# Order of two- and three-tile batch chunks in the pipelined embedding and tower kernel

A Trainium2 kernel in raw Bass, reviewed for correctness before it was run.

## The reference

~~~python
import numpy as np
import jax
import jax.numpy as jnp
def _softmax(x, axis=-1):
    return jax.nn.softmax(x, axis=axis)
def _gelu(x):
    return jax.nn.gelu(x, approximate=True)
def _silu(x):
    return jax.nn.silu(x)
def _sigmoid(x):
    return jax.nn.sigmoid(x)
def _layernorm(x, axis=-1, eps=1e-05):
    m = jnp.mean(x, axis=axis, keepdims=True)
    v = jnp.var(x, axis=axis, keepdims=True)
    return (x - m) / jnp.sqrt(v + eps)
def _scatter_add(tgt, idx, src, axis=0):
    return tgt.at[idx].add(src)
def _segment_sum(src, seg, n):
    return jax.ops.segment_sum(src, seg, n)
kernel_name = 'mk_dlrm_tower_d1_rec_r8_c82fa5'
def setup_inputs(seed: int=0):
    np.random.seed(seed)
    _w = jnp.asarray
    def _rec_inputs():
        import jax
        import jax.numpy as jnp
        _tk = jax.random.key(seed)
        dense_ctx = jax.random.normal(jax.random.fold_in(_tk, 190), (2048, 16), jnp.float32)
        ids = jnp.stack([jax.random.randint(jax.random.fold_in(_tk, 200 + f), (2048,), 0, v, jnp.int32) for f, v in enumerate([1000, 125000, 1250, 1250, 1250, 125000, 1000, 12500, 1250, 12500, 1000, 12500, 1000, 12500, 1000, 125000, 12500, 1000, 12500, 1250, 1250, 1250, 1000, 1000, 1000, 12500, 12500, 1000, 1250, 1000, 1250, 1000])], axis=1)
        tbl_0 = 0.05 * jax.random.normal(jax.random.fold_in(_tk, 500 + 0), (1000, 64), jnp.float32)
        tbl_1 = 0.05 * jax.random.normal(jax.random.fold_in(_tk, 500 + 1), (125000, 64), jnp.float32)
        tbl_2 = 0.05 * jax.random.normal(jax.random.fold_in(_tk, 500 + 2), (1250, 64), jnp.float32)
        tbl_3 = 0.05 * jax.random.normal(jax.random.fold_in(_tk, 500 + 3), (1250, 64), jnp.float32)
        tbl_4 = 0.05 * jax.random.normal(jax.random.fold_in(_tk, 500 + 4), (1250, 64), jnp.float32)
        tbl_5 = 0.05 * jax.random.normal(jax.random.fold_in(_tk, 500 + 5), (125000, 64), jnp.float32)
        tbl_6 = 0.05 * jax.random.normal(jax.random.fold_in(_tk, 500 + 6), (1000, 64), jnp.float32)
        tbl_7 = 0.05 * jax.random.normal(jax.random.fold_in(_tk, 500 + 7), (12500, 64), jnp.float32)
        tbl_8 = 0.05 * jax.random.normal(jax.random.fold_in(_tk, 500 + 8), (1250, 64), jnp.float32)
        tbl_9 = 0.05 * jax.random.normal(jax.random.fold_in(_tk, 500 + 9), (12500, 64), jnp.float32)
        tbl_10 = 0.05 * jax.random.normal(jax.random.fold_in(_tk, 500 + 10), (1000, 64), jnp.float32)
        tbl_11 = 0.05 * jax.random.normal(jax.random.fold_in(_tk, 500 + 11), (12500, 64), jnp.float32)
        tbl_12 = 0.05 * jax.random.normal(jax.random.fold_in(_tk, 500 + 12), (1000, 64), jnp.float32)
        tbl_13 = 0.05 * jax.random.normal(jax.random.fold_in(_tk, 500 + 13), (12500, 64), jnp.float32)
        tbl_14 = 0.05 * jax.random.normal(jax.random.fold_in(_tk, 500 + 14), (1000, 64), jnp.float32)
        tbl_15 = 0.05 * jax.random.normal(jax.random.fold_in(_tk, 500 + 15), (125000, 64), jnp.float32)
        tbl_16 = 0.05 * jax.random.normal(jax.random.fold_in(_tk, 500 + 16), (12500, 64), jnp.float32)
        tbl_17 = 0.05 * jax.random.normal(jax.random.fold_in(_tk, 500 + 17), (1000, 64), jnp.float32)
        tbl_18 = 0.05 * jax.random.normal(jax.random.fold_in(_tk, 500 + 18), (12500, 64), jnp.float32)
        tbl_19 = 0.05 * jax.random.normal(jax.random.fold_in(_tk, 500 + 19), (1250, 64), jnp.float32)
        tbl_20 = 0.05 * jax.random.normal(jax.random.fold_in(_tk, 500 + 20), (1250, 64), jnp.float32)
        tbl_21 = 0.05 * jax.random.normal(jax.random.fold_in(_tk, 500 + 21), (1250, 64), jnp.float32)
        tbl_22 = 0.05 * jax.random.normal(jax.random.fold_in(_tk, 500 + 22), (1000, 64), jnp.float32)
        tbl_23 = 0.05 * jax.random.normal(jax.random.fold_in(_tk, 500 + 23), (1000, 64), jnp.float32)
        tbl_24 = 0.05 * jax.random.normal(jax.random.fold_in(_tk, 500 + 24), (1000, 64), jnp.float32)
        tbl_25 = 0.05 * jax.random.normal(jax.random.fold_in(_tk, 500 + 25), (12500, 64), jnp.float32)
        tbl_26 = 0.05 * jax.random.normal(jax.random.fold_in(_tk, 500 + 26), (12500, 64), jnp.float32)
        tbl_27 = 0.05 * jax.random.normal(jax.random.fold_in(_tk, 500 + 27), (1000, 64), jnp.float32)
        tbl_28 = 0.05 * jax.random.normal(jax.random.fold_in(_tk, 500 + 28), (1250, 64), jnp.float32)
        tbl_29 = 0.05 * jax.random.normal(jax.random.fold_in(_tk, 500 + 29), (1000, 64), jnp.float32)
        tbl_30 = 0.05 * jax.random.normal(jax.random.fold_in(_tk, 500 + 30), (1250, 64), jnp.float32)
        tbl_31 = 0.05 * jax.random.normal(jax.random.fold_in(_tk, 500 + 31), (1000, 64), jnp.float32)
        _rk = jax.random.fold_in(_tk, 7)
        W_top1 = 0.0441942 * jax.random.normal(jax.random.fold_in(_tk, 801), (512, 512), jnp.float32)
        W_top2 = 0.0441942 * jax.random.normal(jax.random.fold_in(_tk, 802), (512, 256), jnp.float32)
        W_top3 = 0.0625 * jax.random.normal(jax.random.fold_in(_tk, 803), (256, 1), jnp.float32)
        b_top1 = jnp.zeros((512,), jnp.float32)
        b_top2 = jnp.zeros((256,), jnp.float32)
        return (dense_ctx, ids, tbl_0, tbl_1, tbl_2, tbl_3, tbl_4, tbl_5, tbl_6, tbl_7, tbl_8, tbl_9, tbl_10, tbl_11, tbl_12, tbl_13, tbl_14, tbl_15, tbl_16, tbl_17, tbl_18, tbl_19, tbl_20, tbl_21, tbl_22, tbl_23, tbl_24, tbl_25, tbl_26, tbl_27, tbl_28, tbl_29, tbl_30, tbl_31, W_top1, b_top1, W_top2, b_top2, W_top3)
    dense_ctx, ids, tbl_0, tbl_1, tbl_2, tbl_3, tbl_4, tbl_5, tbl_6, tbl_7, tbl_8, tbl_9, tbl_10, tbl_11, tbl_12, tbl_13, tbl_14, tbl_15, tbl_16, tbl_17, tbl_18, tbl_19, tbl_20, tbl_21, tbl_22, tbl_23, tbl_24, tbl_25, tbl_26, tbl_27, tbl_28, tbl_29, tbl_30, tbl_31, W_top1, b_top1, W_top2, b_top2, W_top3 = _rec_inputs()
    def _L0_rec_setup():
        import jax, jax.numpy as jnp
        import numpy as np
        NUM_FIELDS = 32
        BATCH = 2048
        EMBED_DIM = 64
        _pairs = np.array([(i, j) for i in range(NUM_FIELDS - 1) for j in range(i + 1, NUM_FIELDS)], dtype=np.int32)
        ROW = jnp.asarray(_pairs[:, 0])
        COL = jnp.asarray(_pairs[:, 1])
        key = jax.random.key(seed)
        x = jax.random.normal(key, (BATCH, NUM_FIELDS, EMBED_DIM), dtype=jnp.float32)
        return {'x': x}
    _L0_rec_all = _L0_rec_setup()
    _L0_rec_in = {k: v for k, v in _L0_rec_all.items() if k in ()}
    del _L0_rec_all
    return {'dense_ctx': dense_ctx, 'ids': ids, 'tbl_0': tbl_0, 'tbl_1': tbl_1, 'tbl_2': tbl_2, 'tbl_3': tbl_3, 'tbl_4': tbl_4, 'tbl_5': tbl_5, 'tbl_6': tbl_6, 'tbl_7': tbl_7, 'tbl_8': tbl_8, 'tbl_9': tbl_9, 'tbl_10': tbl_10, 'tbl_11': tbl_11, 'tbl_12': tbl_12, 'tbl_13': tbl_13, 'tbl_14': tbl_14, 'tbl_15': tbl_15, 'tbl_16': tbl_16, 'tbl_17': tbl_17, 'tbl_18': tbl_18, 'tbl_19': tbl_19, 'tbl_20': tbl_20, 'tbl_21': tbl_21, 'tbl_22': tbl_22, 'tbl_23': tbl_23, 'tbl_24': tbl_24, 'tbl_25': tbl_25, 'tbl_26': tbl_26, 'tbl_27': tbl_27, 'tbl_28': tbl_28, 'tbl_29': tbl_29, 'tbl_30': tbl_30, 'tbl_31': tbl_31, 'W_top1': W_top1, 'b_top1': b_top1, 'W_top2': W_top2, 'b_top2': b_top2, 'W_top3': W_top3}
def reference(dense_ctx, ids, tbl_0, tbl_1, tbl_2, tbl_3, tbl_4, tbl_5, tbl_6, tbl_7, tbl_8, tbl_9, tbl_10, tbl_11, tbl_12, tbl_13, tbl_14, tbl_15, tbl_16, tbl_17, tbl_18, tbl_19, tbl_20, tbl_21, tbl_22, tbl_23, tbl_24, tbl_25, tbl_26, tbl_27, tbl_28, tbl_29, tbl_30, tbl_31, W_top1, b_top1, W_top2, b_top2, W_top3):
    import jax
    import jax.numpy as jnp
    def _L0_rec_ref(x):
        import jax, jax.numpy as jnp
        import numpy as np
        NUM_FIELDS = 32
        BATCH = 2048
        EMBED_DIM = 64
        _pairs = np.array([(i, j) for i in range(NUM_FIELDS - 1) for j in range(i + 1, NUM_FIELDS)], dtype=np.int32)
        ROW = jnp.asarray(_pairs[:, 0])
        COL = jnp.asarray(_pairs[:, 1])
        s = jnp.sum(x, axis=-1)
        return s[:, ROW] * s[:, COL]
    e = jnp.stack([tbl_0[ids[:, 0]], tbl_1[ids[:, 1]], tbl_2[ids[:, 2]], tbl_3[ids[:, 3]], tbl_4[ids[:, 4]], tbl_5[ids[:, 5]], tbl_6[ids[:, 6]], tbl_7[ids[:, 7]], tbl_8[ids[:, 8]], tbl_9[ids[:, 9]], tbl_10[ids[:, 10]], tbl_11[ids[:, 11]], tbl_12[ids[:, 12]], tbl_13[ids[:, 13]], tbl_14[ids[:, 14]], tbl_15[ids[:, 15]], tbl_16[ids[:, 16]], tbl_17[ids[:, 17]], tbl_18[ids[:, 18]], tbl_19[ids[:, 19]], tbl_20[ids[:, 20]], tbl_21[ids[:, 21]], tbl_22[ids[:, 22]], tbl_23[ids[:, 23]], tbl_24[ids[:, 24]], tbl_25[ids[:, 25]], tbl_26[ids[:, 26]], tbl_27[ids[:, 27]], tbl_28[ids[:, 28]], tbl_29[ids[:, 29]], tbl_30[ids[:, 30]], tbl_31[ids[:, 31]]], axis=1)
    z = _L0_rec_ref(e)
    z = z.reshape(z.shape[0], -1)
    h = jnp.concatenate([z, dense_ctx], axis=1)
    h = jnp.maximum(h @ W_top1 + b_top1, 0.0)
    h = jnp.maximum(h @ W_top2 + b_top2, 0.0)
    y = h @ W_top3
    return y
_drawn_inputs = setup_inputs
def setup_inputs(seed=0):
    import zlib
    import numpy as np
    out = dict(_drawn_inputs(seed))
    spreads = {'b_top1': (0.0, 0.1), 'b_top2': (0.0, 0.1)}
    factors = {}
    for name, (base, spread) in spreads.items():
        noise = np.random.default_rng([zlib.crc32(name.encode()), seed]).standard_normal(out[name].shape)
        drawn = base * np.exp(spread * noise) if base else spread * noise
        out[name] = jnp.asarray(drawn.astype(out[name].dtype))
    for name, factor in factors.items():
        out[name] = (out[name] * factor).astype(out[name].dtype)
    return out
~~~

## The kernel before

This version passed the check below.

~~~python
from contextlib import ExitStack
import concourse.bass as bass
from concourse import mybir
P = 128
BATCH = 2048
FIELDS = 32
EMBED = 64
DENSE = 16
PAIRS = FIELDS * (FIELDS - 1) // 2
H1 = 512
H2 = 256
TILES = BATCH // P
K1 = (PAIRS + DENSE) // P
K2 = H1 // P
K3 = H2 // P
HALF = FIELDS // 2
RING = HALF - 1
VOCAB = [1000, 125000, 1250, 1250, 1250, 125000, 1000, 12500, 1250, 12500, 1000, 12500, 1000, 12500, 1000, 125000,
         12500, 1000, 12500, 1250, 1250, 1250, 1000, 1000, 1000, 12500, 12500, 1000, 1250, 1000, 1250, 1000]
SLOTS = [f for v in (1000, 1250, 12500, 125000) for f in range(FIELDS) if VOCAB[f] == v]
CHUNK_TILES = [2, 2, 2, 3, 3, 2, 2]
CHUNK_SELECTED = [0, 0, 2, 3, 4, 4, 4]
CHUNKS = len(CHUNK_TILES)
FIRST_TILE = [sum(CHUNK_TILES[:c]) for c in range(CHUNKS)]
CT = max(CHUNK_TILES)
CHUNK = CT * P
A_SLOTS = VOCAB.count(1000)
B_SLOTS = VOCAB.count(1250)
SMALL = A_SLOTS + B_SLOTS
MIDDLE = VOCAB.count(12500)
M_SEL = max(CHUNK_SELECTED)
A_GROUPS = A_SLOTS // 2
B_GROUPS = (B_SLOTS + 1) // 2
S_GROUPS = A_GROUPS + B_GROUPS
SEL_SLOTS = SMALL + M_SEL
LA, LB, LM = 16, 20, 98
A_COLS = A_GROUPS * LA
B_COLS = B_GROUPS * LB
S_COLS = A_COLS + B_COLS
V_SMALL = 2 * S_COLS
RS_COLS = S_COLS + M_SEL * LM
SHIFT = 17
MULTIPLIER = {LA: 16384, LB: 13108, LM: 2675}
for _length, _rows in ((LA, 1000), (LB, 1250), (LM, 12500)):
    assert (_rows >> 1) * MULTIPLIER[_length] < 1 << 24
    assert all(((r >> 1) * MULTIPLIER[_length]) >> SHIFT == r // _length for r in range(_rows))
HALF_ROW = EMBED // 2
BLOCKS = [("a", j * A_COLS // 2, A_COLS // 2) for j in range(2)]
BLOCKS += [("b", A_COLS + at, n) for at, n in ((0, 2 * B_COLS // 5), (2 * B_COLS // 5, 2 * B_COLS // 5),
                                               (4 * B_COLS // 5, B_COLS - 4 * B_COLS // 5))]
A_BLOCKS = 2
SMALL_BLOCKS = len(BLOCKS)
BLOCKS += [("m", S_COLS + m * LM, LM) for m in range(M_SEL)]
BLOCK_SLOTS = 4
BLOCK_VALUES = max(n * (HALF_ROW if kind == "m" else EMBED) for kind, _, n in BLOCKS)
ADD_AFTER = [39, 44, 59, 66]
MIDDLE_SUMS = {(2, "before small picks"): 0, (2, "after small picks"): 1, (3, "between small picks"): 2,
               (4, "between small picks"): 3}
MIDDLE_SUM_PARTS = 2
EARLY_FROM = 3
LOAD_AFTER_GATHERS = 1
CCE_VALUES = 2048
BY_HALF = (list(range(A_GROUPS)) + list(range(A_SLOTS, A_SLOTS + B_GROUPS))
           + list(range(A_GROUPS, A_SLOTS)) + list(range(A_SLOTS + B_GROUPS, SMALL)) + [None]
           + list(range(SMALL, SEL_SLOTS)))
W2_AT = 0
W3_AT = W2_AT + K2 * H2
B1_AT = W3_AT + K3
B2_AT = B1_AT + K2
ID_AT = B2_AT + K3
WEIGHT_COLS = ID_AT + P
GATHER_BUFFERS = 3
GATHERED = [CHUNK_TILES[c] * (FIELDS - SMALL - CHUNK_SELECTED[c]) for c in range(CHUNKS)]
GATHER_ROWS = [max(GATHERED[s::GATHER_BUFFERS]) for s in range(GATHER_BUFFERS)]
SPLIT_LAYER2 = (5, 6)
BANK = 512
BANKS = 3
BANK_ORDER = [(layer, c, m) for c in range(CHUNKS) for layer, n in (("l1", K2), ("l2", K3)) for m in range(n)]
BANK_USE = {use: n for n, use in enumerate(BANK_ORDER)}
def _small(c):
    return [("small", c, t) for t in range(CHUNK_TILES[c])]
def _middle(c):
    return [("middle", c, t) for t in range(CHUNK_TILES[c] if CHUNK_SELECTED[c] else 0)]
CANDIDATE_ORDER = [use for c in range(CHUNKS) for use in _small(c) + _middle(c)]
CANDIDATE_USE = {use: n for n, use in enumerate(CANDIDATE_ORDER)}
SMALL_SPLIT_STEPS = 2 * 2 * (3 + 2)
MIDDLE_SPLIT_STEPS = 3 + 2
def _middle_splits(c):
    return CHUNK_SELECTED[c]
def h1_parts_before(c):
    return K2 * sum(x < c for x in SPLIT_LAYER2)
def pair_order():
    return [(i, (i + d) % FIELDS) for d in range(1, HALF) for i in range(FIELDS)] + [
        (i, i + HALF) for i in range(HALF)]
def build_program(nc, ids, ids_by_slot, dense, w1, weights, multipliers, rows_a, rows_b, rows_m, tables, hi_dram, out):
    f32 = mybir.dt.float32
    f32r = mybir.dt.float32r
    bf16 = mybir.dt.bfloat16
    i32 = mybir.dt.int32
    ALU = mybir.AluOpType
    ACT = mybir.ActivationFunctionType
    AX = mybir.AxisListType
    with ExitStack() as stack:
        hold = stack.enter_context
        ids_sb = hold(nc.sbuf_tensor([P, TILES, FIELDS], i32))
        hi_int = hold(nc.sbuf_tensor([P, TILES, SEL_SLOTS], i32))
        lo = hold(nc.sbuf_tensor([P, TILES, SEL_SLOTS], f32))
        lo_small = hold(nc.sbuf_tensor([P, TILES, A_SLOTS + 2 * B_GROUPS], bf16))
        hi_by_slot = hold(nc.sbuf_tensor([len(BY_HALF), BATCH], bf16))
        multiplier = hold(nc.sbuf_tensor([len(BY_HALF), 1], f32))
        blocks = hold(nc.sbuf_tensor([P, BLOCK_SLOTS, BLOCK_VALUES], f32))
        row_sums = hold(nc.sbuf_tensor([P, RS_COLS], f32))
        rest = hold(nc.sbuf_tensor([P, RS_COLS], f32))
        small_parts = hold(nc.sbuf_tensor([P, 3, V_SMALL], bf16))
        middle_parts = hold(nc.sbuf_tensor([P, 3, M_SEL * LM], bf16))
        small_hot = hold(nc.sbuf_tensor([P, 2, S_GROUPS, CHUNK], bf16))
        middle_hot = hold(nc.sbuf_tensor([P, 2, M_SEL, CHUNK], bf16))
        lo_hot = hold(nc.sbuf_tensor([P, CT, V_SMALL], bf16))
        picked = hold(nc.sbuf_tensor([P, CT, V_SMALL], f32))
        picked_middle = hold(nc.sbuf_tensor([P, 2, M_SEL, LM], bf16))
        lane64 = hold(nc.sbuf_tensor([P, 1], f32))
        lane128 = hold(nc.sbuf_tensor([P, 1], f32))
        count_small = hold(nc.sbuf_tensor([P, V_SMALL], bf16))
        count_middle = hold(nc.sbuf_tensor([P, LM], f32))
        gathered = hold(nc.sbuf_tensor([P, sum(GATHER_ROWS), EMBED], f32))
        sums = hold(nc.sbuf_tensor([P, 2, CT, FIELDS + HALF], f32))
        dense_sb = hold(nc.sbuf_tensor([P, TILES, DENSE], f32))
        w_sb = hold(nc.sbuf_tensor([P, WEIGHT_COLS], f32))
        w1_hi = hold(nc.sbuf_tensor([P, K1, H1], f32r))
        w1_lo = hold(nc.sbuf_tensor([P, K1, H1], f32r))
        z = hold(nc.sbuf_tensor([P, 2, CT, PAIRS + DENSE], f32))
        zt_hi = hold(nc.sbuf_tensor([P, K1, CHUNK], f32r))
        zt_lo = hold(nc.sbuf_tensor([P, K1, CHUNK], f32r))
        hidden = hold(nc.sbuf_tensor([P, K2 + K3, CHUNK], f32))
        h1_hi = hold(nc.sbuf_tensor([P, K2, CHUNK], f32r))
        h1_lo = hold(nc.sbuf_tensor([P, K2, CHUNK], f32r))
        w2_hi = hold(nc.sbuf_tensor([P, K2, H2], f32r))
        w2_lo = hold(nc.sbuf_tensor([P, K2, H2], f32r))
        y_sb = hold(nc.sbuf_tensor([1, BATCH], f32))
        zt_ps = hold(nc.psum_tensor([P, 2, BANK], f32))
        bank_ps = hold(nc.psum_tensor([P, BANKS, BANK], f32))
        cand_ps = hold(nc.psum_tensor([P, 2, BANK], f32))
        y_ps = hold(nc.psum_tensor([1, BANK], f32))
        ids_loaded = hold(nc.semaphore("ids_loaded"))
        ids_by_slot_loaded = hold(nc.semaphore("ids_by_slot_loaded"))
        multipliers_loaded = hold(nc.semaphore("multipliers_loaded"))
        hi_stored = hold(nc.semaphore("hi_stored"))
        dense_loaded = hold(nc.semaphore("dense_loaded"))
        w1_loaded = hold(nc.semaphore("w1_loaded"))
        weights_loaded = hold(nc.semaphore("weights_loaded"))
        block_loaded = [hold(nc.semaphore(f"block_loaded_{s}")) for s in range(BLOCK_SLOTS)]
        block_added = [hold(nc.semaphore(f"block_added_{s}")) for s in range(BLOCK_SLOTS)]
        block_summed = hold(nc.semaphore("block_summed"))
        hi_spread = [hold(nc.semaphore(f"hi_spread_{s}")) for s in range(2)]
        constants_ready = hold(nc.semaphore("constants_ready"))
        parts_cleared = hold(nc.semaphore("parts_cleared"))
        hi_steps = hold(nc.semaphore("hi_steps"))
        lo_steps = hold(nc.semaphore("lo_steps"))
        hi_ready = hold(nc.semaphore("hi_ready"))
        split_steps = hold(nc.semaphore("split_steps"))
        hot_ready = hold(nc.semaphore("hot_ready"))
        lo_hot_ready = hold(nc.semaphore("lo_hot_ready"))
        candidates_ready = hold(nc.semaphore("candidates_ready"))
        candidates_read = hold(nc.semaphore("candidates_read"))
        rows_gathered = [hold(nc.semaphore(f"rows_gathered_{c}")) for c in range(CHUNKS)]
        small_summed = hold(nc.semaphore("small_summed"))
        rows_summed = hold(nc.semaphore("rows_summed"))
        sums_extended = hold(nc.semaphore("sums_extended"))
        w1_hi_ready = hold(nc.semaphore("w1_hi_ready"))
        w2_hi_ready = hold(nc.semaphore("w2_hi_ready"))
        w2_lo_ready = hold(nc.semaphore("w2_lo_ready"))
        h1_hi_ready = hold(nc.semaphore("h1_hi_ready"))
        h1_lo_ready = hold(nc.semaphore("h1_lo_ready"))
        w1_lo_ready = hold(nc.semaphore("w1_lo_ready"))
        z_ready = hold(nc.semaphore("z_ready"))
        dense_placed = hold(nc.semaphore("dense_placed"))
        z_transposed = hold(nc.semaphore("z_transposed"))
        zt_hi_ready = hold(nc.semaphore("zt_hi_ready"))
        zt_lo_ready = hold(nc.semaphore("zt_lo_ready"))
        bank_filled = hold(nc.semaphore("bank_filled"))
        bank_read = hold(nc.semaphore("bank_read"))
        y_filled = hold(nc.semaphore("y_filled"))
        y_read = hold(nc.semaphore("y_read"))
        y_stored = hold(nc.semaphore("y_stored"))
        block = hold(nc.Block())
        w2 = w_sb[:, W2_AT:W3_AT].rearrange("p (k m) -> p k m", k=K2)
        w3 = w_sb[:, W3_AT:B1_AT]
        b1 = w_sb[:, B1_AT:B2_AT]
        b2 = w_sb[:, B2_AT:ID_AT]
        identity = w_sb[:, ID_AT:ID_AT + P]
        slot_ids = z[0:len(BY_HALF)].rearrange("p b t k -> p (b t k)").bitcast(i32)
        w1_whole = hidden[:].rearrange("p k n -> p (k n)")[:, 0:K1 * H1]
        h1, h2 = hidden[:, 0:K2], hidden[:, K2:K2 + K3]
        def gathered_rows(c):
            first = sum(GATHER_ROWS[:c % GATHER_BUFFERS])
            return gathered[:, first:first + GATHERED[c], :].rearrange("p (t s) e -> p t s e", t=CHUNK_TILES[c])
        def additions(n):
            return sum(BLOCKS[x][0] == "m" for x in range(n % BLOCK_SLOTS, n + 1, BLOCK_SLOTS))
        def sums_through(n):
            return n + 1 if n < SMALL_BLOCKS else SMALL_BLOCKS + (n + 1 - SMALL_BLOCKS) * MIDDLE_SUM_PARTS
        @block.sync
        def _(sp):
            def load_block(n):
                kind, first, cols = BLOCKS[n]
                if n >= BLOCK_SLOTS:
                    sp.wait_ge(block_summed, sums_through(n - BLOCK_SLOTS))
                if kind == "m":
                    source = rows_m[n - SMALL_BLOCKS][0]
                else:
                    rows, at = (rows_a, first) if kind == "a" else (rows_b, first - A_COLS)
                    source = rows[:, at * EMBED:(at + cols) * EMBED]
                sp.dma_start(blocks[:, n % BLOCK_SLOTS, 0:source.shape[1]],
                             source).then_inc(block_loaded[n % BLOCK_SLOTS], 16)
            sp.dma_start(slot_ids[:, 0:BATCH], ids_by_slot).then_inc(ids_by_slot_loaded, 16)
            sp.wait_ge(ids_loaded, 16)
            for n in range(SMALL_BLOCKS):
                load_block(n)
            sp.dma_start(w1_whole, w1).then_inc(w1_loaded, 16)
            sp.wait_ge(hi_spread[0], 32)
            sp.dma_start(w_sb[:], weights).then_inc(weights_loaded, 16)
            sp.dma_start(dense_sb[:], dense).then_inc(dense_loaded, 16)
            for n in range(SMALL_BLOCKS, len(BLOCKS)):
                if n == SMALL_BLOCKS + LOAD_AFTER_GATHERS:
                    sp.wait_ge(rows_gathered[0], 16 * GATHERED[0])
                if n >= SMALL_BLOCKS + 2:
                    sp.wait_ge(block_added[(n - 2) % BLOCK_SLOTS], 16 * additions(n - 2))
                load_block(n)
            sp.wait_ge(y_read, CHUNKS)
            sp.dma_start(out.rearrange("b o -> o b"), y_sb[:]).then_inc(y_stored, 16)
            sp.wait_ge(y_stored, 16)
        @block.gpsimd
        def _(pool):
            def add_second_halves(n):
                values = BLOCKS[n][2] * HALF_ROW
                pool.wait_ge(block_loaded[n % BLOCK_SLOTS], 16 * (n // BLOCK_SLOTS + 1))
                pool.dma_start(blocks[:, n % BLOCK_SLOTS, 0:values], rows_m[n - SMALL_BLOCKS][1], accum_op=ALU.add,
                               max_dma_last_dim=4 * CCE_VALUES).then_inc(block_added[n % BLOCK_SLOTS], 16)
            for h in range(2):
                nc.gpsimd.iota(lane64[h * 64:h * 64 + 64, :], [[0, 1]], 0, 1,
                               allow_small_or_imprecise_dtypes=True).then_inc(constants_ready, 1)
            pool.wait_ge(constants_ready, 2)
            nc.gpsimd.iota(lane128[:], [[0, 1]], 0, 1, allow_small_or_imprecise_dtypes=True).then_inc(constants_ready, 1)
            nc.gpsimd.iota(count_small[:, 0:2 * A_COLS], [[1, LA], [0, 2 * A_GROUPS]], 0, 0,
                           allow_small_or_imprecise_dtypes=True).then_inc(constants_ready, 1)
            nc.gpsimd.iota(count_small[:, 2 * A_COLS:], [[1, LB], [0, 2 * B_GROUPS]], 0, 0,
                           allow_small_or_imprecise_dtypes=True).then_inc(constants_ready, 1)
            nc.gpsimd.iota(count_middle[:], [[1, LM]], 0, 0,
                           allow_small_or_imprecise_dtypes=True).then_inc(constants_ready, 1)
            pool.wait_ge(ids_loaded, 16)
            started = 0
            for c in range(CHUNKS):
                rows = gathered_rows(c)
                if c >= GATHER_BUFFERS:
                    pool.wait_ge(rows_summed, c - GATHER_BUFFERS + 1)
                for t in range(CHUNK_TILES[c]):
                    for n, slot in enumerate(range(SMALL + CHUNK_SELECTED[c], FIELDS)):
                        if started in ADD_AFTER:
                            add_second_halves(SMALL_BLOCKS + ADD_AFTER.index(started))
                        started += 1
                        pool.indirect_dma_start(
                            rows[:, t, n, :], None, tables[slot],
                            bass.IndirectOffsetOnAxis(ap=ids_sb[:, FIRST_TILE[c] + t, slot:slot + 1], axis=0),
                        ).then_inc(rows_gathered[c], 16)
        @block.vector
        def _(dve):
            def sum_block(n, parts=None):
                kind, at, cols = BLOCKS[n]
                if kind == "m":
                    row, total = HALF_ROW, MIDDLE_SUM_PARTS
                    dve.wait_ge(block_added[n % BLOCK_SLOTS], 16 * additions(n))
                else:
                    row, total = EMBED, 1
                    dve.wait_ge(block_loaded[n % BLOCK_SLOTS], 16 * (n // BLOCK_SLOTS + 1))
                for part in parts or range(total):
                    first, end = cols * part // total, cols * (part + 1) // total
                    nc.vector.tensor_reduce(
                        row_sums[:, at + first:at + end],
                        blocks[:, n % BLOCK_SLOTS, first * row:end * row].rearrange("p (c e) -> p c e", e=row),
                        axis=AX.X, op=ALU.add).then_inc(block_summed, 1)
            def split(regions, parts, step):
                for r in range(3):
                    source = row_sums if r == 0 else rest
                    for p0, p1, src, dst, n in regions:
                        nc.vector.tensor_copy(parts[p0:p1, r, dst:dst + n],
                                              source[p0:p1, src:src + n]).then_inc(split_steps, 1)
                    step += len(regions)
                    dve.wait_ge(split_steps, step)
                    if r < 2:
                        for p0, p1, src, dst, n in regions:
                            nc.vector.tensor_tensor(rest[p0:p1, src:src + n], source[p0:p1, src:src + n],
                                                    parts[p0:p1, r, dst:dst + n],
                                                    op=ALU.subtract).then_inc(split_steps, 1)
                        step += len(regions)
                        dve.wait_ge(split_steps, step)
                return step
            def make_lo_hot(c):
                nt, t0 = CHUNK_TILES[c], FIRST_TILE[c]
                for at, first, slots, length in ((0, 0, A_SLOTS, LA), (2 * A_COLS, A_SLOTS, 2 * B_GROUPS, LB)):
                    end = at + slots * length
                    nc.vector.tensor_tensor(
                        lo_hot[:, 0:nt, at:end].rearrange("p t (l f) -> p t l f", l=length),
                        count_small[:, None, at:end].to_broadcast([P, nt, end - at]).rearrange(
                            "p t (l f) -> p t l f", l=length),
                        lo_small[:, t0:t0 + nt, None, first:first + slots].to_broadcast([P, nt, length, slots]),
                        op=ALU.is_equal).then_inc(lo_hot_ready, 1)
            def make_small_hot(c):
                dve.wait_ge(hi_spread[c % 2], 16 * sum(2 + (CHUNK_SELECTED[x] > 0) for x in range(c % 2, c + 1, 2)))
                hot = small_hot[:, c % 2, :, 0:CHUNK_TILES[c] * P]
                nc.vector.tensor_scalar(hot, hot, lane64[:], None, op0=ALU.is_equal).then_inc(hot_ready, 1)
            def make_middle_hot(c):
                if CHUNK_SELECTED[c]:
                    hot = middle_hot[:, c % 2, 0:CHUNK_SELECTED[c], 0:CHUNK_TILES[c] * P]
                    nc.vector.tensor_scalar(hot, hot, lane128[:], None, op0=ALU.is_equal).then_inc(hot_ready, 1)
            def sum_rows(c):
                nt = CHUNK_TILES[c]
                first_gathered = SMALL + CHUNK_SELECTED[c]
                dve.wait_ge(rows_gathered[c], 16 * nt * (FIELDS - first_gathered))
                nc.vector.tensor_reduce(sums[:, c % 2, 0:nt, first_gathered:FIELDS], gathered_rows(c), axis=AX.X,
                                        op=ALU.add).then_inc(rows_summed, 1)
            def sum_middle_table(chunk, place, step, parts=None):
                m = MIDDLE_SUMS.get((chunk, place))
                if m is None:
                    return step
                sum_block(SMALL_BLOCKS + m, parts)
                dve.wait_ge(block_summed, sums_through(SMALL_BLOCKS + m))
                return split([(0, P, S_COLS + m * LM, m * LM, LM)], middle_parts, step)
            def early_hot(c):
                return EARLY_FROM <= c < CHUNKS - 1 and (c, "between small picks") not in MIDDLE_SUMS
            def pick_small(c, step):
                nt = CHUNK_TILES[c]
                s = sums[:, c % 2]
                dve.wait_ge(lo_hot_ready, 2 * c + 2)
                for t in range(nt):
                    if t == 1 and (c, "between small picks") in MIDDLE_SUMS:
                        sum_block(SMALL_BLOCKS + MIDDLE_SUMS[c, "between small picks"], [0])
                    if t == 2:
                        step = sum_middle_table(c, "between small picks", step, [1])
                    if t == nt - 1 and early_hot(c):
                        make_small_hot(c + 1)
                    n = CANDIDATE_USE["small", c, t]
                    dve.wait_ge(candidates_ready, n + 1)
                    nc.vector.tensor_tensor(picked[:, t], lo_hot[:, t], cand_ps[:, n % 2, 0:V_SMALL],
                                            op=ALU.mult).then_inc(candidates_read, 1)
                dve.wait_ge(candidates_read, CANDIDATE_USE["small", c, nt - 1] + 1)
                nc.vector.tensor_reduce(
                    s[:, 0:nt, 0:A_SLOTS],
                    picked[:, 0:nt, 0:2 * A_COLS].rearrange("p t (l f) -> p t f l", l=LA), axis=AX.X, op=ALU.add
                ).then_inc(small_summed, 1)
                nc.vector.tensor_reduce(
                    s[:, 0:nt, A_SLOTS:SMALL],
                    picked[:, 0:nt, 2 * A_COLS:].rearrange("p t (l f) -> p t f l", l=LB)[:, :, 0:B_SLOTS, :],
                    axis=AX.X, op=ALU.add).then_inc(small_summed, 1)
                return step
            def pick_middle(c, t0, t1):
                for t in range(t0, t1 if CHUNK_SELECTED[c] else 0):
                    n = CANDIDATE_USE["middle", c, t]
                    dve.wait_ge(candidates_read, n - 1)
                    dve.wait_ge(candidates_ready, n + 1)
                    for m in range(CHUNK_SELECTED[c]):
                        slot = SMALL + m
                        last = nc.vector.scalar_tensor_tensor(
                            picked_middle[:, n % 2, m], count_middle[:], lo[:, FIRST_TILE[c] + t, slot:slot + 1],
                            cand_ps[:, n % 2, m * LM:(m + 1) * LM], op0=ALU.is_equal, op1=ALU.mult,
                            accum_out=sums[:, c % 2, t, slot:slot + 1])
                    last.then_inc(candidates_read, 1)
            def multiply_pairs(c):
                nt = CHUNK_TILES[c]
                s = sums[:, c % 2, 0:nt]
                dve.wait_ge(small_summed, 2 * c + 2)
                nc.vector.tensor_copy(s[:, :, FIELDS:FIELDS + HALF], s[:, :, 0:HALF]).then_inc(sums_extended, 1)
                dve.wait_ge(rows_summed, c + 1)
                if CHUNK_SELECTED[c]:
                    dve.wait_ge(candidates_read, CANDIDATE_USE["middle", c, nt - 1] + 1)
                dve.wait_ge(sums_extended, c + 1)
                if c >= 2:
                    dve.wait_ge(z_transposed, K1 * (c - 1))
                row = s.ap[0]
                pitch = FIELDS + HALF
                first = bass.AP(tensor=s.tensor, offset=s.offset, ap=[list(row), [pitch, nt], [0, RING], [1, FIELDS]])
                second = bass.AP(tensor=s.tensor, offset=s.offset + 1,
                                 ap=[list(row), [pitch, nt], [1, RING], [1, FIELDS]])
                nc.vector.tensor_tensor(
                    z[:, c % 2, 0:nt, 0:RING * FIELDS].rearrange("p t (d i) -> p t d i", d=RING),
                    first, second, op=ALU.mult).then_inc(z_ready, 1)
                nc.vector.tensor_tensor(z[:, c % 2, 0:nt, RING * FIELDS:PAIRS], s[:, :, 0:HALF], s[:, :, HALF:FIELDS],
                                        op=ALU.mult).then_inc(z_ready, 1)
            def split_h1(c, m0, m1):
                cols = CHUNK_TILES[c] * P
                for m in range(m0, m1 if c in SPLIT_LAYER2 else m0):
                    dve.wait_ge(h1_hi_ready, h1_parts_before(c) + m + 1)
                    if c:
                        dve.wait_ge(bank_filled, BANK_USE["l2", c - 1, K3 - 1] + 1)
                    nc.vector.tensor_tensor(h1_lo[:, m, 0:cols], h1[:, m, 0:cols], h1_hi[:, m, 0:cols].bitcast(f32),
                                            op=ALU.subtract).then_inc(h1_lo_ready, 1)
            def split_z(c):
                cols = CHUNK_TILES[c] * P
                for k in range(K1):
                    n = c * K1 + k
                    dve.wait_ge(zt_hi_ready, n + 1)
                    nc.vector.tensor_tensor(zt_lo[:, k, 0:cols], zt_ps[:, n % 2, 0:cols],
                                            zt_hi[:, k, 0:cols].bitcast(f32), op=ALU.subtract).then_inc(zt_lo_ready, 1)
            nc.vector.memset(small_parts[:], 0.0).then_inc(parts_cleared, 1)
            dve.wait_ge(ids_by_slot_loaded, 16)
            halves = slot_ids[:, 0:BATCH]
            nc.vector.tensor_scalar(halves, halves, 1, None, op0=ALU.logical_shift_right).then_inc(hi_steps, 1)
            dve.wait_ge(hi_steps, 1)
            dve.wait_ge(multipliers_loaded, 16)
            nc.vector.tensor_scalar(halves, halves, multiplier[:], None, op0=ALU.mult).then_inc(hi_steps, 1)
            dve.wait_ge(hi_steps, 2)
            nc.vector.tensor_scalar(halves, halves, SHIFT, None, op0=ALU.logical_shift_right).then_inc(hi_steps, 1)
            dve.wait_ge(hi_steps, 3)
            nc.vector.tensor_copy(hi_by_slot[:], halves).then_inc(hi_ready, 1)
            dve.wait_ge(ids_loaded, 16)
            nc.vector.tensor_scalar(hi_int[:], ids_sb[:, :, 0:SEL_SLOTS], 1, None,
                                    op0=ALU.logical_shift_right).then_inc(lo_steps, 1)
            dve.wait_ge(lo_steps, 1)
            classes = ((0, A_SLOTS, LA), (A_SLOTS, SMALL, LB), (SMALL, SEL_SLOTS, LM))
            for s0, s1, length in classes:
                nc.vector.tensor_scalar(hi_int[:, :, s0:s1], hi_int[:, :, s0:s1], float(MULTIPLIER[length]), None,
                                        op0=ALU.mult).then_inc(lo_steps, 1)
            dve.wait_ge(lo_steps, 4)
            nc.vector.tensor_scalar(hi_int[:], hi_int[:], SHIFT, None, op0=ALU.logical_shift_right).then_inc(lo_steps, 1)
            dve.wait_ge(lo_steps, 5)
            for s0, s1, length in classes:
                nc.vector.scalar_tensor_tensor(lo[:, :, s0:s1], hi_int[:, :, s0:s1], float(-length),
                                               ids_sb[:, :, s0:s1], op0=ALU.mult, op1=ALU.add).then_inc(lo_steps, 1)
            dve.wait_ge(lo_steps, 8)
            nc.vector.tensor_copy(lo_small[:], lo[:, :, 0:A_SLOTS + 2 * B_GROUPS]).then_inc(lo_steps, 1)
            dve.wait_ge(lo_steps, 9)
            dve.wait_ge(constants_ready, 6)
            make_lo_hot(0)
            dve.wait_ge(parts_cleared, 1)
            step = 0
            for first, end, src, dst, n in ((0, A_BLOCKS, 0, 0, A_COLS), (A_BLOCKS, SMALL_BLOCKS, A_COLS, 2 * A_COLS, B_COLS)):
                for m in range(first, end):
                    sum_block(m)
                dve.wait_ge(block_summed, end)
                step = split([(h * 64, h * 64 + 64, src, dst + h * n, n) for h in range(2)], small_parts, step)
            make_small_hot(0)
            make_middle_hot(0)
            for c in range(CHUNKS):
                step = sum_middle_table(c, "before small picks", step)
                step = pick_small(c, step)
                step = sum_middle_table(c, "after small picks", step)
                if c + 1 < CHUNKS:
                    make_lo_hot(c + 1)
                pick_middle(c, 0, 1)
                if c + 1 < CHUNKS:
                    if not early_hot(c):
                        make_small_hot(c + 1)
                    make_middle_hot(c + 1)
                if c:
                    split_h1(c - 1, 0, 2)
                pick_middle(c, 1, CHUNK_TILES[c])
                if c:
                    split_h1(c - 1, 2, K2)
                step = sum_middle_table(c, "before pairs", step)
                sum_rows(c)
                multiply_pairs(c)
                if c == 0:
                    dve.wait_ge(w1_hi_ready, 1)
                    nc.vector.tensor_tensor(w1_lo[:].rearrange("p k m -> p (k m)"), w1_whole,
                                            w1_hi[:].rearrange("p k m -> p (k m)").bitcast(f32),
                                            op=ALU.subtract).then_inc(w1_lo_ready, 1)
                split_z(c)
                if c == 1:
                    dve.wait_ge(w2_hi_ready, 1)
                    nc.vector.tensor_tensor(w2_lo[:], w2, w2_hi[:].bitcast(f32),
                                            op=ALU.subtract).then_inc(w2_lo_ready, 1)
            split_h1(CHUNKS - 1, 0, K2)
        @block.scalar
        def _(act):
            def spread_hi(c):
                first, n = FIRST_TILE[c] * P, CHUNK_TILES[c] * P
                if c >= 2:
                    act.wait_ge(candidates_ready, CANDIDATE_USE[_small(c - 2)[-1]] + 1)
                    if CHUNK_SELECTED[c - 2]:
                        act.wait_ge(candidates_ready, CANDIDATE_USE[_middle(c - 2)[-1]] + 1)
                for h in range(2):
                    source = hi_dram[None, h * S_GROUPS:(h + 1) * S_GROUPS, first:first + n]
                    act.dma_start(small_hot[h * 64:h * 64 + 64, c % 2, :, 0:n],
                                  source.to_broadcast([64, S_GROUPS, n])).then_inc(hi_spread[c % 2], 16)
                if CHUNK_SELECTED[c]:
                    source = hi_dram[None, 2 * S_GROUPS:2 * S_GROUPS + CHUNK_SELECTED[c], first:first + n]
                    act.dma_start(middle_hot[:, c % 2, 0:CHUNK_SELECTED[c], 0:n],
                                  source.to_broadcast([P, CHUNK_SELECTED[c], n])).then_inc(hi_spread[c % 2], 16)
            def place_dense(c):
                nt, t0 = CHUNK_TILES[c], FIRST_TILE[c]
                if c >= 2:
                    act.wait_ge(z_transposed, K1 * (c - 1))
                nc.scalar.copy(z[:, c % 2, 0:nt, PAIRS:], dense_sb[:, t0:t0 + nt, :]).then_inc(dense_placed, 1)
            def read_outputs(c):
                first, n = FIRST_TILE[c] * P, CHUNK_TILES[c] * P
                act.wait_ge(y_filled, c + 1)
                nc.scalar.copy(y_sb[:, first:first + n], y_ps[:, 0:n]).then_inc(y_read, 1)
            def run_chunk(c):
                cols = CHUNK_TILES[c] * P
                for k in range(K1):
                    n = c * K1 + k
                    act.wait_ge(z_transposed, n + 1)
                    nc.scalar.copy(zt_hi[:, k, 0:cols], zt_ps[:, n % 2, 0:cols]).then_inc(zt_hi_ready, 1)
                if c + 1 < CHUNKS:
                    place_dense(c + 1)
                if c:
                    read_outputs(c - 1)
                if c + 2 < CHUNKS:
                    spread_hi(c + 2)
                for m in range(K2):
                    n = BANK_USE["l1", c, m]
                    act.wait_ge(bank_filled, n + 1)
                    nc.scalar.activation(h1[:, m, 0:cols], bank_ps[:, n % BANKS, 0:cols], ACT.Relu,
                                         bias=b1[:, m:m + 1]).then_inc(bank_read, 1)
                    if c in SPLIT_LAYER2:
                        act.wait_ge(bank_read, n + 1)
                        nc.scalar.copy(h1_hi[:, m, 0:cols], h1[:, m, 0:cols]).then_inc(h1_hi_ready, 1)
                for m in range(K3):
                    n = BANK_USE["l2", c, m]
                    act.wait_ge(bank_filled, n + 1)
                    nc.scalar.activation(h2[:, m, 0:cols], bank_ps[:, n % BANKS, 0:cols], ACT.Relu,
                                         bias=b2[:, m:m + 1]).then_inc(bank_read, 1)
            act.dma_start(multiplier[:], multipliers).then_inc(multipliers_loaded, 16)
            act.dma_start(ids_sb[:], ids).then_inc(ids_loaded, 16)
            act.wait_ge(hi_ready, 1)
            act.dma_start(hi_dram, hi_by_slot[:]).then_inc(hi_stored, 16)
            act.wait_ge(hi_stored, 16)
            spread_hi(0)
            act.wait_ge(w1_loaded, 16)
            spread_hi(1)
            nc.scalar.copy(w1_hi[:].rearrange("p k m -> p (k m)"), w1_whole).then_inc(w1_hi_ready, 1)
            act.wait_ge(dense_loaded, 16)
            act.wait_ge(hi_ready, 1)
            act.wait_ge(weights_loaded, 16)
            nc.scalar.copy(w2_hi[:], w2).then_inc(w2_hi_ready, 1)
            act.wait_ge(w1_lo_ready, 1)
            place_dense(0)
            for c in range(CHUNKS):
                run_chunk(c)
            read_outputs(CHUNKS - 1)
        @block.tensor
        def _(pe):
            def take_bank(n):
                if n >= BANKS:
                    pe.wait_ge(bank_read, n - BANKS + 1)
                return bank_ps[:, n % BANKS]
            def select(use):
                kind, c, t = use
                n = CANDIDATE_USE[use]
                if n >= 2:
                    pe.wait_ge(candidates_read, n - 1)
                made = sum(1 + (CHUNK_SELECTED[x] > 0) for x in range(c)) + (1 if kind == "small" else 2)
                pe.wait_ge(hot_ready, made)
                pe.wait_ge(split_steps, SMALL_SPLIT_STEPS + (MIDDLE_SPLIT_STEPS * _middle_splits(c) if kind == "middle" else 0))
                bank = cand_ps[:, n % 2]
                lanes = slice(t * P, (t + 1) * P)
                if kind == "small":
                    for g in range(S_GROUPS):
                        if g < A_GROUPS:
                            at, pitch, length, n_groups, first = 0, A_COLS, LA, A_GROUPS, g
                        else:
                            at, pitch, length, n_groups, first = 2 * A_COLS, B_COLS, LB, B_GROUPS, g - A_GROUPS
                        to = bank[:, at:at + 2 * pitch].rearrange("p (l h g) -> p g h l", h=2, g=n_groups)[:, first]
                        for r in range(3):
                            by = small_parts[:, r, at:at + 2 * pitch].rearrange("p (h c) -> p h c", h=2)[
                                :, :, first * length:(first + 1) * length]
                            last = nc.tensor.matmul(to, small_hot[:, c % 2, g, lanes], by, start=r == 0, stop=r == 2)
                else:
                    for m in range(CHUNK_SELECTED[c]):
                        for r in range(3):
                            last = nc.tensor.matmul(bank[:, m * LM:(m + 1) * LM], middle_hot[:, c % 2, m, lanes],
                                                    middle_parts[:, r, m * LM:(m + 1) * LM], start=r == 0, stop=r == 2)
                last.then_inc(candidates_ready, 1)
            def layer3(c):
                n = CHUNK_TILES[c] * P
                if c:
                    pe.wait_ge(y_read, c)
                for k in range(K3):
                    pe.wait_ge(bank_read, BANK_USE["l2", c, k] + 1)
                    last = nc.tensor.matmul(y_ps[:, 0:n], w3[:, k:k + 1], h2[:, k, 0:n], start=k == 0, stop=k == K3 - 1)
                last.then_inc(y_filled, 1)
            def run_chunk(c):
                nt = CHUNK_TILES[c]
                cols = nt * P
                between = _small(c + 1) + _middle(c + 1) if c + 1 < CHUNKS else []
                steps = K2 + 1
                late = (c + 1, "between small picks") in MIDDLE_SUMS
                def fill(step):
                    first, end = ((len(between) * s + (0 if late else steps // 2)) // steps for s in (step, step + 1))
                    for use in between[first:end]:
                        select(use)
                pe.wait_ge(z_ready, 2 * c + 2)
                pe.wait_ge(dense_placed, c + 1)
                for k in range(K1):
                    n = c * K1 + k
                    if n >= 2:
                        pe.wait_ge(zt_lo_ready, n - 1)
                    for t in range(nt):
                        last = nc.tensor.transpose(zt_ps[:, n % 2, t * P:(t + 1) * P],
                                                   z[:, c % 2, t, k * P:(k + 1) * P], identity)
                    last.then_inc(z_transposed, 1)
                    if k == 1 and c:
                        layer3(c - 1)
                fill(0)
                if c == 0:
                    pe.wait_ge(w1_lo_ready, 1)
                for m in range(K2):
                    bank = take_bank(BANK_USE["l1", c, m])[:, 0:cols]
                    for k in range(K1):
                        if m == 0:
                            pe.wait_ge(zt_lo_ready, c * K1 + k + 1)
                        w_hi, w_lo = (w[:, k, m * P:(m + 1) * P] for w in (w1_hi, w1_lo))
                        z_hi, z_lo = zt_hi[:, k, 0:cols], zt_lo[:, k, 0:cols]
                        nc.tensor.matmul(bank, w_hi, z_hi, start=k == 0, stop=False)
                        nc.tensor.matmul(bank, w_hi, z_lo, start=False, stop=False)
                        last = nc.tensor.matmul(bank, w_lo, z_hi, start=False, stop=k == K1 - 1)
                    last.then_inc(bank_filled, 1)
                    fill(m + 1)
                banks = [take_bank(BANK_USE["l2", c, m])[:, 0:cols] for m in range(K3)]
                for k in range(K2):
                    if c in SPLIT_LAYER2:
                        pe.wait_ge(w2_lo_ready, 1)
                        pe.wait_ge(h1_lo_ready, h1_parts_before(c) + k + 1)
                        products = [(w2_hi, h1_hi), (w2_hi, h1_lo), (w2_lo, h1_hi)]
                    else:
                        pe.wait_ge(bank_read, BANK_USE["l1", c, k] + 1)
                        products = [(w2, h1)]
                    for m in range(K3):
                        for n, (w, h) in enumerate(products):
                            last = nc.tensor.matmul(banks[m], w[:, k, m * P:(m + 1) * P], h[:, k, 0:cols],
                                                    start=k == 0 and n == 0, stop=k == K2 - 1 and n == len(products) - 1)
                        if k == K2 - 1:
                            last.then_inc(bank_filled, 1)
            for use in _small(0) + _middle(0):
                select(use)
            pe.wait_ge(weights_loaded, 16)
            for c in range(CHUNKS):
                run_chunk(c)
            layer3(CHUNKS - 1)
def kernel(**inputs):
    import numpy as _np
    import concourse.bacc as _bacc
    from concourse import mybir as _mybir
    from concourse.bass_utils import run_bass_kernel_spmd as _run
    nc = _bacc.Bacc("TRN2", target_bir_lowering=False, num_devices=1)
    arrays = {}
    def put(name, a):
        arrays[name] = a = _np.ascontiguousarray(a)
        return nc.dram_tensor(name, a.shape, _mybir.dt.from_np(a.dtype), kind="ExternalInput").ap()
    tables = [_np.asarray(inputs[f"tbl_{f}"]) for f in SLOTS]
    def streamed(slots, halves, lanes, length):
        groups = len(slots) // halves
        a = _np.zeros((halves, groups, lanes * length, EMBED), _np.float32)
        for n, slot in enumerate(slots):
            if slot is not None:
                a[n // groups, n % groups, :len(tables[slot])] = tables[slot]
        a = a.reshape(halves, groups, lanes, length, EMBED).transpose(0, 2, 1, 3, 4)
        return a.reshape(halves * lanes, groups * length, EMBED)
    def by_half_rows(a):
        return a.reshape(P, -1, 2, HALF_ROW).transpose(2, 0, 1, 3).reshape(2, P, -1)
    row_of = {}
    for i in range(FIELDS - 1):
        for j in range(i + 1, FIELDS):
            row_of[i, j] = row_of[j, i] = len(row_of) // 2
    order = [row_of[SLOTS[i], SLOTS[j]] for i, j in pair_order()] + list(range(PAIRS, PAIRS + DENSE))
    def by_tile(a):
        return a.reshape(TILES, P, -1).transpose(1, 0, 2)
    def by_partition(w):
        w = _np.asarray(w).reshape(-1, P, w.shape[-1] if w.ndim > 1 else 1)
        return w.transpose(1, 0, 2).reshape(P, -1)
    weights = _np.concatenate(
        [by_partition(inputs[n]) for n in ("W_top2", "W_top3", "b_top1", "b_top2")]
        + [_np.eye(P, dtype=_np.float32)], axis=1)
    multipliers = _np.zeros((len(BY_HALF), 1), _np.float32)
    for n, slot in enumerate(BY_HALF):
        if slot is not None:
            multipliers[n, 0] = MULTIPLIER[LA if slot < A_SLOTS else LB if slot < SMALL else LM]
    ids = _np.asarray(inputs["ids"])[:, SLOTS]
    by_slot = _np.zeros((len(BY_HALF), TILES, P), ids.dtype)
    for n, slot in enumerate(BY_HALF):
        if slot is not None:
            by_slot[n] = ids[:, slot].reshape(TILES, P)
    gathered_tables = [put(f"table_{s}", tables[s]) if s >= SMALL + min(CHUNK_SELECTED) else None
                       for s in range(FIELDS)]
    build_program(
        nc, put("ids", by_tile(ids)), put("ids_by_slot", by_slot.reshape(-1, BATCH)),
        put("dense_ctx", by_tile(_np.asarray(inputs["dense_ctx"]))),
        put("w1", by_partition(_np.asarray(inputs["W_top1"])[order])), put("weights", weights),
        put("multipliers", multipliers),
        put("rows_a", streamed(list(range(A_SLOTS)), 2, 64, LA).reshape(P, -1)),
        put("rows_b", streamed(list(range(A_SLOTS, SMALL)) + [None], 2, 64, LB).reshape(P, -1)),
        [put(f"rows_m{m}", by_half_rows(streamed([SMALL + m], 1, P, LM))) for m in range(M_SEL)],
        gathered_tables,
        nc.dram_tensor("hi_by_slot", (len(BY_HALF), BATCH), _mybir.dt.bfloat16, kind="Internal").ap(),
        nc.dram_tensor("out", (BATCH, 1), _mybir.dt.float32, kind="ExternalOutput").ap())
    r = _run(nc, [arrays], core_ids=[0])
    return r.results[0]["out"]
~~~

## The change

The batch of 16 tiles is processed in seven chunks, and this version moves the two three-tile chunks one place earlier, so the sizes become 2, 2, 3, 3, 2, 2, 2. Larger chunks then run while there is still much gather and table work to overlap, and the last three chunks are short. Everything else is derived from `CHUNK_TILES`: gather counts, buffer rows, candidate bank order, first tiles and the PE's interleaving of selections. The schedule of middle-table additions and sums stays as it was.

~~~diff
--- before.py
+++ after.py
@@ -17,9 +17,9 @@
 RING = HALF - 1
 VOCAB = [1000, 125000, 1250, 1250, 1250, 125000, 1000, 12500, 1250, 12500, 1000, 12500, 1000, 12500, 1000, 125000,
          12500, 1000, 12500, 1250, 1250, 1250, 1000, 1000, 1000, 12500, 12500, 1000, 1250, 1000, 1250, 1000]
 SLOTS = [f for v in (1000, 1250, 12500, 125000) for f in range(FIELDS) if VOCAB[f] == v]
-CHUNK_TILES = [2, 2, 2, 3, 3, 2, 2]
+CHUNK_TILES = [2, 2, 3, 3, 2, 2, 2]
 CHUNK_SELECTED = [0, 0, 2, 3, 4, 4, 4]
 CHUNKS = len(CHUNK_TILES)
 FIRST_TILE = [sum(CHUNK_TILES[:c]) for c in range(CHUNKS)]
 CT = max(CHUNK_TILES)
~~~

## The check

The check is the build for the chip, then a run in the instruction-level simulator with its race detector on. The run must end, and the outputs must be finite and agree with the reference within bounds. The ways it can end:

A. it passes
B. a data race: two accesses to the same memory (SBUF, PSUM or DRAM) that nothing orders, a PSUM bank conflict among them
C. a semaphore race: a wait that different increments can meet, or an increment or clear that is not ordered with a wait and can change what the wait sees
D. deadlock or hang: instructions wait on each other for ever, whether the build finds the cycle, the simulator stops, or the run times out
E. NaN or inf turns up in an output or on the way
F. wrong values: finite, but they differ from the reference by more than the check allows
G. a read of memory that was never written or still holds another tile's data, or an access out of bounds
H. the build refuses the kernel: no space, an operand or instruction that the hardware rules do not allow, or a check of the builder such as low-precision accumulation
I. the chip stops the program with an error

## The review, before the run

**Sizes.** `FIRST_TILE` becomes 0, 2, 4, 7, 10, 12, 14, and the tiles still total 16. `CT` stays 3, so columns per chunk are at most 384, which fits one 512-word bank.

`GATHERED` goes from 22, 22, 18, 24, 21, 14, 14 to 22, 22, 27, 24, 14, 14, 14. `GATHER_ROWS` becomes 24, 22, 27, or 73 rows in place of 64. That adds 2304 bytes per partition. The SBUF tensors total about 206,900 bytes, and the Trainium skill (SBUF page) gives about 208 KiB usable (212,992 bytes), so it fits. PSUM is unchanged at 2+3+2+1 = 8 banks.

**Gather buffers.** Reuse is held by `pool.wait_ge(rows_summed, c - GATHER_BUFFERS + 1)`. The slot bases 0, 24 and 46 do not overlap. Safe.

**Additions on the Pool queue.** Chunk 2 now covers gathers 44 to 70, so the addition at 66 falls in chunk 2 instead of chunk 3. It waits for `block_loaded[0]` at 48, which is blocks 0, 4 and 8. Beyond SP's earlier waits on `ids_loaded` and `hi_spread[0]`, block 8's load needs only `block_summed` at 5, `rows_gathered[0]`, and the additions of blocks 5 and 6 at 39 and 44. No cycle there.

**Candidate banks.** Uses now number 0–1, 2–3, 4–9, 10–15, 16–19 for chunks 0 to 4. Both PE and DVE index through `CANDIDATE_USE`, and reuse is held by `pe.wait_ge(candidates_read, n - 1)`. Safe.

**Chunk 2 with three tiles.** Tables 0 and 1 are summed "before small picks" and "after small picks", which do not depend on the tile count. PE's `middle` wait is 20 + 5·2 = 30. DVE reaches 30 after small uses 4, 5 and 6, all of which PE issues before use 7. Safe.

**Hot buffers, `z`, `sums`, `zt`.** `spread_hi` waits on the last candidates of chunk c−2. `z` waits on `z_transposed`. The `slot_ids` alias of `z` is finished before `hi_ready`. These waits are written per chunk and hold for any size up to three.

**Middle sums placed "between small picks".** This deserves the least trust. `MIDDLE_SUMS` still names `(3, "between small picks"): 2` and `(4, "between small picks"): 3`. In `pick_small` the work is tied to literal tile indices:
- At `t == 1`, `sum_block(..., [0])` sums the first half.
- At `if t == 2:`, `sum_middle_table(c, "between small picks", step, [1])` sums the second half and runs the split into `middle_parts`.

Chunk 3 has three tiles: `block_summed` reaches 5+6 = 11 and `split_steps` reaches 20+15 = 35. PE's wait for chunk 3 is 20 + 5·3 = 35, so it passes.

Chunk 4 had three tiles and now has two, so `for t in range(nt)` gives only 0 and 1. The first half of block 8 is summed and `block_summed` reaches 12. The `t == 2` branch never runs, so the second half is never summed and table 3 is never split. No other place handles that table: `(4, "before pairs")` is not a key, and no later chunk names table 3. `split_steps` stops at 35.

PE's `select` for `("middle", 4, 0)` waits for `SMALL_SPLIT_STEPS + MIDDLE_SPLIT_STEPS * _middle_splits(c)` = 20 + 5·4 = 40. In `run_chunk(3)` there are now four uses in five steps with `late` true, so `fill(3)` issues use 18 after layer-1 part 2, and PE stops there.

DVE finishes the small picks of chunk 4 and then waits in `pick_middle(4, 0, 1)` for `candidates_ready` at 19. ACT waits for the `bank_filled` of layer-1 part 3 in chunk 3, and SP waits for `y_read` at 7. Nothing can raise `split_steps`.

The PE wait stands before the matmuls, so unsplit `middle_parts` are never read. The failure is therefore a stop, not wrong values or a read of unwritten memory. No race that would be reported earlier was found in chunks 0 to 3.

**Chances.** A 2%, B 2%, C 1%, D 91%, E 0.5%, F 1%, G 1%, H 1%, I 0.5%.

Forecast: D

## The result

The version deadlocked.

~~~text
DeadlockException: Deadlock detected!
simulate(): machine quiescent with 55 timeline(s) still parked — deadlock:
  core 0 I-1097: parked on SemWait { wait: SyncWait { sync_type: semaphore, id: 149, ant_name: Some("bank_filled"), wait_mode: sem_ge_imm, wait_value: Some(22), wait_reg: None }, receive_overhead_ns: 8 }
  core 0 I-1099: parked on DeviceAcquire { device: Engine { engine: Activation, component: WAIT_STAGE }, role: OTHER, parts: DeviceParts { mask: 65535, mode: 0 } }
  core 0 I-1101: parked on DeviceAcquire { device: Engine { engine: Activation, component: WAIT_STAGE }, role: OTHER, parts: DeviceParts { mask: 65535, mode: 0 } }
  core 0 I-1103: parked on DeviceAcquire { device: Engine { engine: Activation, component: WAIT_STAGE }, role: OTHER, parts: DeviceParts { mask: 65535, mode: 0 } }
  core 0 I-1105: parked on DeviceAcquire { device: Engine { engine: Activation, component: WAIT_STAGE }, role: OTHER, parts: DeviceParts { mask: 65535, mode: 0 } }
  core 0 I-1107: parked on DeviceAcquire { device: Engine { engine: Activation, component: WAIT_STAGE }, role: OTHER, parts: DeviceParts { mask: 65535, mode: 0 } }
  core 0 I-1109: parked on DeviceAcquire { device: Engine { engine: Activation, component: WAIT_STAGE }, role: OTHER, parts: DeviceParts { mask: 65535, mode: 0 } }
  core 0 I-1111: parked on DeviceAcquire { device: Engine { engine: Activation, component: WAIT_STAGE }, role: OTHER, parts: DeviceParts { mask: 65535, mode: 0 } }
  core 0 I-1113: parked on DeviceAcquire { device: Engine { engine: Activation, component: WAIT_STAGE }, role: OTHER, parts: DeviceParts { mask: 65535, mode: 0 } }
  core 0 I-115: parked on SemWait { wait: SyncWait { sync_type: semaphore, id: 152, ant_name: Some("y_read"), wait_mode: sem_ge_imm, wait_value: Some(7), wait_reg: None }, receive_overhead_ns: 0 }
  core 0 I-2021: parked on DeviceAcquire { device: Engine { engine: PE, component: WAIT_STAGE }, role: OTHER, parts: DeviceParts { mask: 65535, mode: 0 } }
  core 0 I-2021: parked on SemWait { wait: SyncWait { sync_type: semaphore, id: 123, ant_name: Some("split_steps"), wait_mode: sem_ge_imm, wait_value: Some(40), wait_reg: None }, receive_overhead_ns: 29 }
  core 0 I-2022: parked on DeviceAcquire { device: Engine { engine: PE, component: WAIT_STAGE }, role: OTHER, parts: DeviceParts { mask: 65535, mode: 0 } }
  core 0 I-2023: parked on DeviceAcquire { device: Engine { engine: PE, component: WAIT_STAGE }, role: OTHER, parts: DeviceParts { mask: 65535, mode: 0 } }
[cut]
~~~

## The repair

A later version passed the same check. Against the failing version:

~~~diff
--- before.py
+++ after.py
@@ -18,7 +18,7 @@
 VOCAB = [1000, 125000, 1250, 1250, 1250, 125000, 1000, 12500, 1250, 12500, 1000, 12500, 1000, 12500, 1000, 125000,
          12500, 1000, 12500, 1250, 1250, 1250, 1000, 1000, 1000, 12500, 12500, 1000, 1250, 1000, 1250, 1000]
 SLOTS = [f for v in (1000, 1250, 12500, 125000) for f in range(FIELDS) if VOCAB[f] == v]
-CHUNK_TILES = [2, 2, 3, 3, 2, 2, 2]
+CHUNK_TILES = [2, 2, 2, 3, 3, 3, 1]
 CHUNK_SELECTED = [0, 0, 2, 3, 4, 4, 4]
 CHUNKS = len(CHUNK_TILES)
 FIRST_TILE = [sum(CHUNK_TILES[:c]) for c in range(CHUNKS)]
@@ -333,7 +333,7 @@
                 for t in range(nt):
                     if t == 1 and (c, "between small picks") in MIDDLE_SUMS:
                         sum_block(SMALL_BLOCKS + MIDDLE_SUMS[c, "between small picks"], [0])
-                    if t == 2:
+                    if t == nt - 1:
                         step = sum_middle_table(c, "between small picks", step, [1])
                     if t == nt - 1 and early_hot(c):
                         make_small_hot(c + 1)
~~~

## Which parts matter

Each of these was run through the same check:

- only the part of the repair at lines 21 to 21 (from `CHUNK_TILES = [2, 2, 3, 3, 2, 2, 2]`) of the failing version: passed the check
- only the part of the repair at lines 336 to 336 (from `if t == 2:`) of the failing version: passed the check

## Why

The fault is a mismatch between the new `CHUNK_TILES = [2, 2, 3, 3, 2, 2, 2]` and work pinned to a literal tile index in `pick_small`. `MIDDLE_SUMS` still holds `(4, "between small picks"): 3`. That entry places the sum and split of the fourth middle table among the small picks of chunk 4.

The work comes in two pieces. At `t == 1`, `sum_block(..., [0])` sums the first half. Under `if t == 2:`, `step = sum_middle_table(c, "between small picks", step, [1])` sums the second half and runs `split` into `middle_parts`. Chunk 4 now has two tiles, so `for t in range(nt)` gives 0 and 1, and the second piece never runs. No other call handles this table: each call looks up its own place in `MIDDLE_SUMS`, and this key is the only one with the value 3.

**The count.** The small tables give `SMALL_SPLIT_STEPS = 2 * 2 * (3 + 2)` = 20 increments of `split_steps`. Each middle table gives 3 + 2 = 5. Tables 0, 1 and 2 are split, so the semaphore stops at 35. For a middle use of chunk 4, `select` waits for 20 + 5·4 = 40. The message shows a PE wait on `split_steps` with `wait_value: Some(40)`.

**Code order.**
- PE, in `run_chunk(3)`: `between` has four uses and `late` is true, so `fill(0)` issues none, and `fill(1)` and `fill(2)` issue the two small uses of chunk 4. `fill(3)`, after layer-1 part 2, reaches `("middle", 4, 0)` and stops at the wait for 40. Layer-1 part 3 comes later in PE's code.
- DVE, trip c = 4: it passes `pick_small` without the split. In `pick_middle(4, 0, 1)` it then waits for `candidates_ready` at 19, which only PE's blocked selection would raise. The printed log is cut, so DVE's line is derived from the code.
- ACT: layer-1 part 3 of chunk 3 is bank use 21, so `act.wait_ge(bank_filled, n + 1)` asks for 22. The message shows `bank_filled` with `Some(22)`.
- SP: it has reached its last compute wait, `y_read` at 7, also in the message.

PE waits for an increment that appears on no executed path. ACT and SP, and by the code DVE, wait behind PE. Reordering could not free it.

**The repair.** Each part alone passed, so either one is enough.

Line 336, `if t == nt - 1:`, ties the second half and the split to the last tile of whatever chunk owns the work. With the failing chunk sizes, chunk 4 then does both halves and the split at t = 1, before its last small pick, and `split_steps` reaches 40. For chunks without a key, `sum_middle_table` returns `step` unchanged, so the wider condition adds nothing there. This cures the cause for any chunk of two or more tiles.

Line 21, `CHUNK_TILES = [2, 2, 2, 3, 3, 3, 1]`, gives chunks 3 and 4, the two with "between small picks" entries, three tiles each. The literal `t == 2` is then reached again. This removes the hang for that schedule but leaves the hidden requirement in the code. Neither part silences the check; in both, the missing split is performed.

A one-tile chunk with a "between small picks" entry would still fail under line 336. The `t == 1` half would be skipped and DVE's own wait on `block_summed` would fall short (not run). The runs do not show which chunk order is faster.

## On a chip

The kernel would hang on a chip too, because PE's wait for `split_steps` at 40 is in its instruction stream and the program built from these chunk sizes has no instruction that can raise the semaphore past 35. The Trainium skill's page on debugging hangs lists an unsatisfiable semaphore wait as a cause of a kernel that never returns, normally reported after the execution timeout. No chip run is shown.

## The review in hindsight

The review was right about both the letter and the place. The deciding step was to compare the keys left in `MIDDLE_SUMS` with the new tile counts: "Chunk 4 had three tiles and now has two, so `for t in range(nt)` gives only 0 and 1." It then checked that no other place handles the table and carried the count through: `split_steps` stops at 35 against a wait for 40.

It also fixed the stopping point. It placed the blocked selection in `fill(3)`, after layer-1 part 2 of chunk 3. That predicts ACT's wait for `bank_filled` at 22 and SP's wait for `y_read` at 7, both in the message. It ruled out wrong values and unwritten reads because PE's wait stands before the matmuls that would read `middle_parts`.

The printed message and the part runs contradict none of this.

## What to carry to other kernels

When a change alters the trip counts of a loop, search the loop body for conditions on literal indices such as `t == 1` or `t == 2`, and check that each is still reached in every trip that owns work there. A side table keyed by trip number, like `MIDDLE_SUMS`, must be checked against the new sizes as well. For each semaphore raised inside such a condition, add up the increments actually executed and compare them with the constant the waiter computes. Placing the work by `nt - 1` instead of a number removes the dependence as long as the loop has enough trips for its other pieces.
